# A change to a kernel

A Trainium2 kernel in Tile for eight cores. Each change is traced through the code before it is run; then its result is given, and at the end why.

## The inputs

From the reference program:

~~~python
kernel_name = 'mk_adaln_d1_jaxref_r4_ea7bb2'
~~~

The reference program's inputs, by name, type and shape, before any split over the cores:

~~~text
L0_attn_X: bfloat16 [2, 2048, 1024]
L0_attn_Wq: bfloat16 [1024, 1024]
L0_attn_Wk: bfloat16 [1024, 256]
L0_attn_Wv: bfloat16 [1024, 256]
L0_attn_Wo: bfloat16 [1024, 1024]
L0_ffn_W: bfloat16 [1024, 1024]
L0_ffn_b: bfloat16 [1024]
L0_ffn_A: bfloat16 [64, 1024]
L0_ffn_B: bfloat16 [1024, 64]
L0_ffn_gate_w: bfloat16 [4, 1024]
L0_ffn_gate_b: bfloat16 [4]
L0_c: bfloat16 [2, 1024]
L0_wmod: bfloat16 [1024, 6144]
~~~

## The kernel

This version passes the check below.

~~~python
import numpy as np
import ml_dtypes
from concourse import mybir
import concourse.bass as bass
from concourse.replica_groups import get_dma_mask_from_physical
from concourse.libnrt import logical_to_physical_core_id, CoreAddress
F32 = mybir.dt.float32
F16 = mybir.dt.float16
BF = mybir.dt.bfloat16
I32 = mybir.dt.int32
AF = mybir.ActivationFunctionType
ALU = mybir.AluOpType
AX = mybir.AxisListType
ET = mybir.EngineType
GROUP = [list(range(8))]
SCALE = float(1.0 / np.sqrt(np.float32(32.0)))
SHIFT = 60.0
NKM = 64
def wait(ns):
    return -ns
GAP = wait(1000)
UNIT = 64.0
DEN_OK = 1e30
BUDGET = {0: 800, 1: 650, 2: 650, 3: 650}
def input_shard_spec():
    return {}
def _tables():
    half = 16
    inv = 1.0 / (10000.0 ** (np.arange(half, dtype=np.float64) / half))
    pos = np.arange(2048, dtype=np.float64)
    ang = pos[:, None] * inv[None, :]
    cos, sin = np.cos(ang), np.sin(ang)
    kt = np.concatenate([cos, -sin, sin], axis=1).reshape(16, 128, 48).astype(np.float32)
    m = np.arange(128) % 16
    qc = cos[:, m].reshape(16, 128, 128).transpose(0, 2, 1)
    qs = sin[:, m].reshape(16, 128, 128).transpose(0, 2, 1)
    qt = np.stack([qc, qs], axis=2).astype(np.float16)
    return kt, qt
def _consts():
    ident = np.eye(128)
    rot = np.zeros((128, 128))
    for blk in range(4):
        for m in range(16):
            rot[blk * 32 + m + 16, blk * 32 + m] = -1.0
            rot[blk * 32 + m, blk * 32 + m + 16] = 1.0
    c16 = np.concatenate([ident, rot], axis=1).astype(np.float16)
    q = np.arange(128)[:, None]
    k = np.arange(128)[None, :]
    mask = np.where(k > q, -1e30, 0.0)
    kk, qq = np.arange(128)[:, None], np.arange(128)[None, :]
    tri = np.where(kk > qq, 0.0, 3e38)
    cbf = np.concatenate([ident, mask, tri], axis=1).astype(ml_dtypes.bfloat16)
    return c16, cbf
def kernel(tc, ins, outs):
    nc = tc.nc
    V, G, A, T = nc.vector, nc.gpsimd, nc.scalar, nc.tensor
    X = ins["L0_attn_X"]
    out = outs[0]
    kt_np, qt_np = _tables()
    c16_np, cbf_np = _consts()
    kt_d = nc.inline_tensor(kt_np, "ktab")
    qt_d = nc.inline_tensor(qt_np, "qtab")
    c16_d = nc.inline_tensor(c16_np, "c16")
    cbf_d = nc.inline_tensor(cbf_np, "cbf")
    CH = [(0, 0), (0, 1), (1, 0), (1, 1)]
    with tc.sbuf_pool(name="cst", bufs=1) as cp, tc.sbuf_pool(name="wrk", bufs=2) as wp, \
            tc.psum_pool(name="psS", bufs=2) as psS, tc.psum_pool(name="psO", bufs=1) as psO, \
            tc.psum_pool(name="psW", bufs=3) as psW, tc.manual_schedule():
        QC = 225
        def psw(shape, dt, name):
            return psW.tile(shape, dt, name=name, tag="W")
        pid = nc.sync.partition_id()
        c_raw = cp.tile([16, 128], BF, name="c_raw")
        A.dma_start(out=c_raw[:], in_=ins["L0_c"][:, :].rearrange("b (k f) -> (b k) f", f=128))
        c16 = cp.tile([128, 256], F16, name="c16t")
        A.dma_start(out=c16[:], in_=c16_d[:, :])
        xs = {i: cp.tile([128, 1024], BF, name=f"x{i}") for i in range(4)}
        def load_x(i):
            b, hf = CH[i]
            nc.sync.dma_start(out=xs[i][:], in_=X[b, bass.ds(hf * 1024 + pid * 128, 128), :])
        wm = cp.tile([128, 8, 6, 128], BF, name="wm")
        wmv = ins["L0_wmod"][:, :].rearrange("(k p) (s f) -> p k s f", p=128, s=6)
        def load_wm(s):
            nc.sync.dma_start(out=wm[:, :, s, :], in_=wmv[:, :, s, bass.ds(pid * 128, 128)])
        load_wm(0)
        load_wm(1)
        load_x(0)
        Wkv = cp.tile([128, 8, 512], BF, name="Wkv")
        nc.sync.dma_start(out=Wkv[:, :, 0:256], in_=ins["L0_attn_Wk"][:, :].rearrange("(k p) f -> p k f", p=128))
        Wq = cp.tile([128, 8, 1024], BF, name="Wq")
        ktab = {hf: cp.tile([128, 48], F32, name=f"ktab{hf}") for hf in range(2)}
        qtab = {hf: cp.tile([128, 2, 128], F16, name=f"qtab{hf}") for hf in range(2)}
        cbf = cp.tile([128, 384], BF, name="cbft")
        Wraw = cp.tile([128, 8, 1024], BF, name="Wraw")
        Wo = cp.tile([128, 8, 1024], BF, name="Wo")
        agr = cp.tile([68, 1024], BF, name="agr")
        Br = cp.tile([128, 8, 64], BF, name="Br")
        BT = cp.tile([65, 1024], BF, name="BT")
        gbrow = cp.tile([1, 68], BF, name="gbrow")
        def load_tab(hf):
            nc.sync.dma_start(out=ktab[hf][:], in_=kt_d[bass.ds(hf * 8 + pid, 1), :, :].rearrange("o p f -> (o p) f"))
            nc.sync.dma_start(out=qtab[hf][:], in_=qt_d[bass.ds(hf * 8 + pid, 1), :, :, :].rearrange("o p c t -> (o p) c t"))
        def load_first():
            G.memset(Wkv[0:1, 0:1, 256:257], 0.0)
            load_tab(0)
            nc.sync.dma_start(out=Wkv[:, :, 256:512], in_=ins["L0_attn_Wv"][:, :].rearrange("(k p) f -> p k f", p=128))
            wqv = ins["L0_attn_Wq"][:, :].rearrange("(k p) f -> p k f", p=128)
            G.memset(Wq[0:1, 0:1, 0:1], 0.0)
            for h in range(2):
                nc.sync.dma_start(out=Wq[:, :, h * 512:h * 512 + 512], in_=wqv[:, :, h * 512:h * 512 + 512])
            load_x(1)
            nc.sync.dma_start(out=cbf[:], in_=cbf_d[:, :])
            load_tab(1)
        wv_ = ins["L0_ffn_W"][:, :].rearrange("(k p) f -> p k f", p=128)
        def load_w():
            G.memset(Wraw[0:1, 0:4:2, 0:1], 0.0)
            for h in range(2):
                nc.sync.dma_start(out=Wraw[:, h * 2:h * 2 + 2, :], in_=wv_[:, h * 2:h * 2 + 2, :])
        def load_rest():
            def held(t):
                V.memset(t, 0.0)
            for i in (2, 3):
                held(xs[i][0:1, 0:1])
                load_x(i)
            for h in (2, 3):
                held(Wraw[0:1, h * 2, 0:1])
                nc.sync.dma_start(out=Wraw[:, h * 2:h * 2 + 2, :], in_=wv_[:, h * 2:h * 2 + 2, :])
            yield GAP
            fill.done.add("ldw")
            for s in (2, 3, 4, 5):
                held(wm[0:1, 0, s, 0:1])
                load_wm(s)
                yield GAP
            held(agr[0:1, 0:1])
            nc.sync.dma_start(out=agr[0:64, :], in_=ins["L0_ffn_A"][:, :])
            nc.sync.dma_start(out=agr[64:68, :], in_=ins["L0_ffn_gate_w"][:, :])
            nc.sync.dma_start(out=Br[:], in_=ins["L0_ffn_B"][:, :].rearrange("(k p) f -> p k f", p=128))
            nc.sync.dma_start(out=BT[64:65, :], in_=ins["L0_ffn_b"][:].unsqueeze(0))
            nc.sync.dma_start(out=gbrow[:, 64:68], in_=ins["L0_ffn_gate_b"][:].unsqueeze(0))
            yield GAP
            wo_ = ins["L0_attn_Wo"][:, :].rearrange("(k p) f -> p k f", p=128)
            for h in range(4):
                held(Wo[0:1, h * 2, 0:1])
                nc.sync.dma_start(out=Wo[:, h * 2:h * 2 + 2, :], in_=wo_[:, h * 2:h * 2 + 2, :])
                yield GAP
        id16 = c16[:, 0:128]
        rot16 = c16[:, 128:256]
        idbf = cbf[:, 0:128]
        mask128 = cbf[:, 128:256]
        maskbf = cbf[:, 128:128 + NKM]
        tri4 = cbf[:, 256:384].unsqueeze(1).to_broadcast([128, 4, 128])
        ones16 = cp.tile([128, 128], F16, name="ones16")
        V.memset(ones16[:], 1.0)
        V.memset(gbrow[:], 0.0)
        def warm(n):
            p = psw([128, 256], F32, "warm")
            for _ in range(2 * n):
                T.matmul(p[:], lhsT=ones16[:], rhs=c16[:], start=True, stop=True)
        QaB = [cp.tile([128, 2, 2, 512], F16, name=f"Qa{i}") for i in range(3)]
        KaB = [cp.tile([128, 2, 2048], F16, name=f"Ka{b}") for b in range(2)]
        send = cp.tile([128, 8, QC], F16, name="send")
        G.memset(send[:, :, 160:193], 0.0)
        G.memset(send[:, :, 160:161], UNIT)
        G.memset(send[:, :, 192:193], 1.0)
        def zero_q(i, p, eng):
            rows = slice(32 + 64 * p, 64 + 64 * p)
            zero(QaB[i][rows].rearrange("p u s t -> p (u s t)"), rows, eng)
        def zero_k(b, p, eng):
            rows = slice(64 - 64 * p, 128 - 64 * p)
            zero(KaB[b][rows, p, :], rows, eng)
        def zero(t, rows, eng):
            if eng is G:
                G.memset(t, 0.0)
            else:
                A.activation(t, ones16[rows, 0:1].to_broadcast([rows.stop - rows.start, 2048]), AF.Copy, scale=0.0)
        for p in range(2):
            zero_q(2, p, G)
        mhalf = cp.tile([128, 1], F32, name="mhalf")
        V.memset(mhalf[:], -0.5)
        fin = Wraw
        tmTs = cp.tile([65, 2, 128], F16, name="tmT")
        V.memset(tmTs[64:65, :, :], 1.0)
        def coll(dst, src, then=None, **kw):
            with tc.collective(replica_groups=GROUP, shared_outs=[dst], sems=1) as cc:
                (s,) = cc.sems
                n = cc.remote_dma_broadcast_einops(dst, src, remote_sem=s, **kw)
                if then:
                    then()
                cc.wait_inc(s, n, acquire=[dst])
        def half_stats(st, h, src):
            V.bn_stats(st[:, h, :], src)
        def ln_finish(st, src, nm, box):
            mv = wp.tile([128, 2], F32, name=f"mv{nm}", tag="mv")
            V.bn_aggr(mv[:], st[:])
            v = wp.tile([128, 1], F32, name=f"v{nm}", tag="v")
            V.tensor_scalar(v[:], mv[:, 1:2], 1e-5, None, op0=ALU.add)
            rstd = wp.tile([128, 1], F32, name=f"rstd{nm}", tag="rstd")
            G.tensor_tensor(rstd[:], v[:], mhalf[:], op=ALU.pow)
            yield wait(1500)
            xn = wp.tile([128, 1024], F16, name=f"xn{nm}", tag="xn")
            for h in range(2):
                hs = slice(h * 512, h * 512 + 512)
                V.tensor_scalar(xn[:, hs], src[:, hs], mv[:, 0:1], rstd[:], op0=ALU.subtract, op1=ALU.mult)
            box.append(xn)
        def normed(src, nm, box):
            st = wp.tile([128, 2, 6], F32, name=f"st{nm}", tag="st")
            for h in range(2):
                half_stats(st, h, src[:, h * 512:h * 512 + 512])
            yield from ln_finish(st, src, nm, box)
        def trans(xn, mod, sh_col, sc_col, nm, act=False):
            pT = psw([128, 8, 128], F16, f"pT{nm}")
            for k in range(8):
                T.transpose(pT[:, k, :], xn[:, k * 128:k * 128 + 128], id16)
            hT = wp.tile([128, 8, 128], F16, name=f"hT{nm}", tag="hT")
            for k in range(8):
                if k == 4:
                    yield 560
                    yield wait(900)
                if act and k % 2:
                    A.activation(hT[:, k, :], pT[:, k, :], AF.Identity, bias=mod[:, k, sh_col:sh_col + 1], scale=mod[:, k, sc_col:sc_col + 1])
                else:
                    V.tensor_scalar(hT[:, k, :], pT[:, k, :], mod[:, k, sc_col:sc_col + 1], mod[:, k, sh_col:sh_col + 1],
                                    op0=ALU.mult, op1=ALU.add)
            yield wait(1800)
            return hT
        e = cp.tile([16, 128], F32, name="e_c")
        A.activation(e[:], c_raw[:], AF.Exp, scale=-1.0)
        V.tensor_scalar(e[:], e[:], 1.0, None, op0=ALU.add)
        V.reciprocal(e[:], e[:])
        for p in range(2):
            zero_k(0, p, A)
            zero_q(0, p, A)
        for p in range(2):
            zero_q(1, p, A)
        sl = cp.tile([16, 128], F16, name="silu")
        V.tensor_tensor(sl[:], c_raw[:], e[:], op=ALU.mult)
        ps = psw([128, 16], F16, "ps_c")
        T.transpose(ps[:], sl[:], c16[0:16, 0:16])
        csT = cp.tile([128, 2, 8], F16, name="csT")
        V.tensor_copy(csT[:].rearrange("p b k -> p (b k)"), ps[:])
        def mod_mm(secs, name):
            p = psw([128, len(secs), 2], F32, name)
            for n, s in enumerate(secs):
                for k in range(8):
                    T.matmul(p[:, n, :], lhsT=wm[:, k, s, :], rhs=csT[:, :, k], start=(k == 0), stop=(k == 7))
            return p
        warm(3)
        pA = mod_mm((0, 1), "ps_modA")
        mA = cp.tile([128, 2, 2], F32, name="mA")
        V.tensor_copy(mA[:, 0, :], pA[:, 0, :])
        V.tensor_scalar(mA[:, 1, :], pA[:, 1, :], 1.0, None, op0=ALU.add)
        modA = cp.tile([128, 8, 4], F32, name="modA")
        def first_then():
            load_first()
        coll(modA[:], mA[:].rearrange("p s b -> p (s b)"), then=first_then, repeat="R p f -> S p R f")
        box0 = []
        for _ in normed(xs[0][:], "q0", box0):
            pass
        for p in range(2):
            zero_k(1, p, G)
        warm(11)
        modBt = cp.tile([128, 8, 8], F32, name="modB")
        def mod_b():
            pB = mod_mm((2, 3, 4, 5), "ps_modB")
            mB = cp.tile([128, 4, 2], F32, name="mB")
            V.tensor_copy(mB[:, 1, :], pB[:, 1, :])
            V.tensor_scalar(mB[:, 2, :], pB[:, 2, :], 1.0, None, op0=ALU.add)
            g = cp.tile([128, 2, 2], F32, name="g_raw")
            V.tensor_copy(g[:, 0, :], pB[:, 0, :])
            V.tensor_copy(g[:, 1, :], pB[:, 3, :])
            sg = cp.tile([128, 2, 2], F32, name="g_sg")
            V.tensor_scalar(sg[:], g[:], 0.0, 2.0, op0=ALU.is_ge, op1=ALU.mult)
            V.tensor_scalar(sg[:], sg[:], 1.0, None, op0=ALU.subtract)
            V.tensor_tensor(g[:], g[:], sg[:], op=ALU.mult)
            V.tensor_scalar(g[:], g[:], 0.25, None, op0=ALU.max)
            V.tensor_tensor(mB[:, 0, :], g[:, 0, :], sg[:, 0, :], op=ALU.mult)
            V.tensor_tensor(mB[:, 3, :], g[:, 1, :], sg[:, 1, :], op=ALU.mult)
            yield 800
            coll(modBt[:], mB[:].rearrange("p s b -> p (s b)"), repeat="R p f -> S p R f")
            yield GAP
        recv, Qa, Ka = {}, {}, {}
        def qkv(c, box=None):
            b, hf = CH[c]
            if box is None:
                box = []
                yield from normed(xs[c][:], f"q{c}", box)
                if c == 3:
                    Qa[c] = QaB[c % 3]
                    clear_max(c)
                yield wait(700)
            hT = yield from trans(box[0], modA, b, 2 + b, f"q{c}")
            if c == 0:
                warm(10)
            pk = psw([128, 512], F32, f"pkv{c}")
            for k in range(8):
                T.matmul(pk[:], lhsT=hT[:, k, :], rhs=Wkv[:, k, :], start=(k == 0), stop=(k == 7))
                if k % 2:
                    yield 526
            kk = wp.tile([128, 8, 32], F16, name=f"kk{c}", tag="kk", bufs=1)
            def copy(o, i):
                if c == 0:
                    A.activation(o, i, AF.Copy)
                else:
                    V.tensor_copy(o, i)
            copy(kk[:].rearrange("p h d -> p (h d)"), pk[:, 0:256])
            copy(send[:, :, 193:225], pk[:, 256:512].rearrange("p (h d) -> p h d", h=8))
            kr = wp.tile([128, 8, 32], F32, name=f"kr{c}", tag="kr", bufs=1)
            kr2 = wp.tile([128, 8, 32], F32, name=f"kr2{c}", tag="kr2", bufs=1)
            cosb = ktab[hf][:, 0:16].unsqueeze(1).to_broadcast([128, 8, 16])
            nsinb = ktab[hf][:, 16:32].unsqueeze(1).to_broadcast([128, 8, 16])
            sinb = ktab[hf][:, 32:48].unsqueeze(1).to_broadcast([128, 8, 16])
            V.tensor_tensor(kr[:, :, 0:16], kk[:, :, 0:16], cosb, op=ALU.mult)
            V.tensor_tensor(kr[:, :, 16:32], kk[:, :, 16:32], cosb, op=ALU.mult)
            V.tensor_tensor(kr2[:, :, 0:16], kk[:, :, 16:32], nsinb, op=ALU.mult)
            V.tensor_tensor(kr2[:, :, 16:32], kk[:, :, 0:16], sinb, op=ALU.mult)
            V.tensor_tensor(send[:, :, 128:160], kr[:], kr2[:], op=ALU.add)
            nj = 2 if c == 0 else 4
            cb_ = qtab[hf][:, 0, :].unsqueeze(1).to_broadcast([128, nj, 128])
            sb_ = qtab[hf][:, 1, :].unsqueeze(1).to_broadcast([128, nj, 128])
            qs = []
            def proj(g):
                pq = psw([128, nj, 128], F32, f"pq{c}{g}")
                for j in range(nj):
                    o = (g * nj + j) * 128
                    for k in range(8):
                        T.matmul(pq[:, j, :], lhsT=Wq[:, k, o:o + 128], rhs=hT[:, k, :], start=(k == 0), stop=(k == 7))
                    if j < nj - 1:
                        yield 540
                q16 = wp.tile([128, nj, 128], F16, name=f"q16{c}{g}", tag="q16")
                copy(q16[:], pq[:])
                qa = wp.tile([128, nj, 128], F16, name=f"qa{c}{g}", tag="qa")
                V.tensor_tensor(qa[:], q16[:], cb_, op=ALU.mult)
                qs.append((q16, qa))
                yield 540
            def rope(g):
                q16, qa = qs[g]
                pr = psw([128, nj, 128], F32, f"pr{c}{g}")
                T.matmul(pr[:].rearrange("p j t -> p (j t)"), lhsT=rot16, rhs=q16[:].rearrange("p j t -> p (j t)"), start=True, stop=True)
                qb = wp.tile([128, nj, 128], F16, name=f"qb{c}{g}", tag="qb", bufs=1)
                V.tensor_tensor(qb[:], pr[:], sb_, op=ALU.mult)
                V.tensor_tensor(send[:, g * nj:g * nj + nj, 0:128], qa[:], qb[:], op=ALU.add)
            yield from proj(0)
            for g in range(1, 8 // nj):
                it = proj(g)
                yield next(it)
                if nj == 4:
                    yield next(it)
                rope(g - 1)
                yield 263
                yield from it
            yield wait(1800)
            rope(8 // nj - 1)
            yield 263
            if c == 0:
                warm(10)
            recv[c] = cp.tile([128, 8, QC], F16, name=f"recv{c}")
            coll(recv[c][:], send[:], then=load_w if c == 0 else None, rearrange="R p S f -> S p R f")
        def unpack(c):
            b, hf = CH[c]
            r = recv[c]
            if hf == 0:
                Ka[b] = KaB[b]
            qa = Qa[c] = QaB[c % 3]
            base = hf * 1024
            def keys(q0, q1, on_act):
                pk = psw([128, q1 - q0, 128], F16, f"pka{c}{q0}")
                for q in range(q0, q1):
                    T.transpose(pk[0:64, q - q0, :], r[:, q, 128:192], id16)
                cols = slice(base + q0 * 128, base + q1 * 128)
                src = pk[0:64].rearrange("p q t -> p (q t)")
                if on_act:
                    A.activation(Ka[b][0:64, 0, cols], src, AF.Copy)
                else:
                    V.tensor_copy(Ka[b][0:64, 0, cols], src)
                return lambda: V.tensor_copy(Ka[b][64:128, 1, cols], Ka[b][0:64, 0, cols])
            if c == 0:
                keys(0, 1, False)()
                second = keys(1, 8, True)
                fill_queries(c, 0, 1)
                yield 600
                yield from row_max(c, 0)
                second()
                fill_queries(c, 1, 2)
                yield 1
                return
            second = keys(0, 8, False)
            fill_queries(c, 0, 2)
            yield 600
            second()
            yield wait(2500)
            yield from row_max(c, 0)
            yield from row_max(c, 1)
            yield wait(3000)
        def row_max(c, hb):
            b, hf = CH[c]
            qa = Qa[c]
            if True:
                mneg = wp.tile([128, 2, 2, 4], F32, name=f"mneg{c}{hb}", tag="mneg")
                for sl_ in range(2):
                    pm = psw([128, 4, 2, NKM], F32, f"pm{c}{hb}{sl_}")
                    for qq in range(4):
                        qb = hb * 4 + qq
                        masked = hf == 0 and qb * 128 < NKM
                        if masked:
                            T.matmul(pm[:, qq, :, :], lhsT=idbf, rhs=maskbf.unsqueeze(1).to_broadcast([128, 2, NKM]), start=True, stop=False)
                        T.matmul(pm[:, qq, :, :], lhsT=qa[:, hb, sl_, qq * 128:qq * 128 + 128], rhs=Ka[b][:, :, 0:NKM],
                                 start=not masked, stop=True)
                    V.tensor_reduce(mneg[:, :, sl_, :].rearrange("p a q -> p q a"), pm[:], axis=AX.X, op=ALU.max, negate=True)
                yield 600
                yield wait(2500)
                if c == 0 and hb == 0:
                    warm(5)
                put_max(c, hb, mneg)
                if c == 0 and hb == 0:
                    warm(12)
        def put_max(c, hb, mneg):
            m16 = wp.tile([128, 16], F16, name=f"m16{c}{hb}", tag="m16")
            V.tensor_scalar(m16[:], mneg[:].rearrange("p a b c -> p (a b c)"), 1.0 / UNIT, -SHIFT / SCALE / UNIT, op0=ALU.mult, op1=ALU.add)
            pt = psw([16, 128], F16, f"pmt{c}{hb}")
            T.transpose(pt[:], m16[:], id16)
            mt = wp.tile([16, 128], F16, name=f"mt{c}{hb}", tag="mt")
            V.tensor_copy(mt[:], pt[:])
            for p in range(2):
                nc.sync.dma_start(out=Qa[c][32 + 64 * p:33 + 64 * p, hb, :, :].rearrange("o s (q t) -> o (s q) t", t=128),
                                  in_=mt[8 * p:8 * p + 8, :])
        def fill_queries(c, u0, u1):
            for g in range(4):
                V.tensor_copy(Qa[c][64 * (g // 2):64 * (g // 2) + 32, u0:u1, g % 2, :].rearrange("p u (r t) -> p u r t", r=4),
                              recv[c][32 * g:32 * g + 32, u0 * 4:u1 * 4, 0:128].rearrange("p (u r) t -> p u r t", u=u1 - u0))
        def clear_max(c):
            for p in range(2):
                G.memset(Qa[c][32 + 64 * p:33 + 64 * p, :, :, :], 0.0)
        def true_max(c):
            b, hf = CH[c]
            for hb in range(2):
                mneg = wp.tile([128, 2, 2, 4], F32, name=f"tneg{c}{hb}", tag="mneg")
                for qq in range(4):
                    nk = (hf * 8 + hb * 4 + qq + 1) * 128
                    for p in range(2):
                        for sl_ in range(2):
                            for k0 in [*range(0, nk - 128, 512), nk - 128]:
                                w = 128 if k0 == nk - 128 else min(512, nk - 128 - k0)
                                pm = psw([128, 512], F32, f"tm{c}{hb}{qq}{p}{sl_}{k0}")
                                last = k0 + w == nk
                                T.matmul(pm[:, 0:w], lhsT=Qa[c][:, hb, sl_, qq * 128:qq * 128 + 128], rhs=Ka[b][:, p, k0:k0 + w],
                                         start=True, stop=not last)
                                if last:
                                    T.matmul(pm[:, 0:w], lhsT=idbf, rhs=mask128, start=False, stop=True)
                                m = mneg[:, p, sl_, qq:qq + 1]
                                if k0 == 0:
                                    V.tensor_reduce(m, pm[:, 0:w], axis=AX.X, op=ALU.max, negate=True)
                                else:
                                    t1 = wp.tile([128, 1], F32, name=f"t1{c}{hb}{qq}{p}{sl_}{k0}", tag="t1")
                                    V.tensor_reduce(t1[:], pm[:, 0:w], axis=AX.X, op=ALU.max, negate=True)
                                    V.tensor_tensor(m, m, t1[:], op=ALU.min)
                put_max(c, hb, mneg)
        WT = cp.tile([128, 8, 1024], BF, name="WT")
        AGT = cp.tile([128, 8, 68], BF, name="AGT")
        def prep_weights():
            for k in range(8):
                p = psw([128, 8, 128], BF, f"pw{k}")
                for o in range(8):
                    T.transpose(p[:, o, :], Wraw[:, o, k * 128:k * 128 + 128], idbf)
                A.activation(WT[:, k, :], p[:].rearrange("p o f -> p (o f)"), AF.Copy)
                yield 540
                yield GAP
        def prep_small():
            p = psw([128, 8, 68], BF, "pag")
            for k in range(8):
                T.transpose(p[:, k, :], agr[:, k * 128:k * 128 + 128], cbf[0:68, 0:68])
            V.tensor_copy(AGT[:], p[:])
            yield 300
            yield GAP
            p = psw([64, 1024], BF, "pbt")
            for k in range(8):
                T.transpose(p[:, k * 128:k * 128 + 128], Br[:, k, :], idbf)
            V.tensor_copy(BT[0:64, :], p[:])
            yield 540
            yield GAP
        gbc = {}
        wmf = wm[:].rearrange("p k s f -> p (k s f)").bitcast(F16)
        mod16 = cp.tile([128, 8, 8], F16, name="mod16")
        def gate_bc():
            V.tensor_copy(mod16[:], modBt[:])
            yield wait(500)
            for n, col in ((0, 0), (1, 6)):
                for b in range(2):
                    gt = gbc[n, b] = wmf[:, (n * 2 + b) * 1024:(n * 2 + b) * 1024 + 1024]
                    for h in range(2):
                        p = psw([128, 4, 128], F32, f"pg{n}{b}{h}")
                        for q in range(4):
                            T.matmul(p[:, q, :], lhsT=mod16[:, h * 4 + q, col + b:col + b + 1].to_broadcast([128, 128]), rhs=id16,
                                     start=True, stop=True)
                        V.tensor_copy(gt[:, h * 512:h * 512 + 512], p[:].rearrange("p q t -> p (q t)"))
                    yield 526
                    yield wait(1500)
        OTr = {}
        x1s = Wkv[:].rearrange("p k f -> p (k f)").bitcast(F32)
        def post(c, tail=False):
            b, hf = CH[c]
            ot = OTr[c]
            x1 = x1s[:, c % 2 * 1024:c % 2 * 1024 + 1024]
            st = wp.tile([128, 2, 6], F32, name=f"stp{c}", tag="st")
            for h in range(2):
                hs = slice(h * 512, h * 512 + 512)
                p = psw([128, 512], F32, f"px1{c}{h}")
                for j in range(8):
                    T.matmul(p[:], lhsT=ot[:, j, 0:128], rhs=Wo[:, j, hs], start=(j == 0), stop=(j == 7))
                    if j % 2:
                        yield 526
                V.tensor_tensor(x1[:, hs], p[:], gbc[0, b][:, hs], op=ALU.mult)
                V.tensor_tensor(x1[:, hs], x1[:, hs], xs[c][:, hs], op=ALU.add)
                half_stats(st, h, x1[:, hs])
            if tail:
                warm(12)
            yield wait(1500)
            box = []
            yield from ln_finish(st, x1, f"p{c}", box)
            yield wait(1000)
            hT = yield from trans(box[0], modBt, 2 + b, 4 + b, f"p{c}")
            fill.done.add(f"px{c}")
            tmT = tmTs[:, c % 2, :]
            ob = wp.tile([128, 1024], BF, name=f"ob{c}", tag="ob")
            obs[c] = ob
            pf = {}
            def ffn(h):
                pf[h] = psw([128, 512], F32, f"pf{c}{h}")
                for k in range(8):
                    T.matmul(pf[h][:], lhsT=hT[:, k, :], rhs=WT[:, k, h * 512:h * 512 + 512], start=(k == 0), stop=False)
                    if k % 2:
                        yield 526
            def ffn_end(h):
                hs = slice(h * 512, h * 512 + 512)
                T.matmul(pf[h][:], lhsT=tmT, rhs=BT[:, hs], start=False, stop=True)
                og = wp.tile([128, 512], F32, name=f"og{c}{h}", tag="og")
                V.tensor_tensor(og[:], pf[h][:], gbc[1, b][:, hs], op=ALU.mult)
                V.tensor_tensor(ob[:, hs], og[:], x1[:, hs], op=ALU.add)
            if tail:
                yield from ffn(0)
            tg = psw([128, 68], F32, f"tg{c}")
            T.matmul(tg[:], lhsT=ones16[0:1, :], rhs=gbrow[:], start=True, stop=False)
            for k in range(8):
                T.matmul(tg[:], lhsT=hT[:, k, :], rhs=AGT[:, k, :], start=False, stop=(k == 7))
            ts = wp.tile([128, 68], F32, name=f"ts{c}", tag="ts")
            V.tensor_copy(ts[:], tg[:])
            yield 320
            L = wp.tile([128, 3], F32, name=f"L{c}", tag="L")
            R_ = wp.tile([128, 3], F32, name=f"R{c}", tag="R")
            s = [ts[:, 64 + q:65 + q] for q in range(4)]
            V.tensor_copy(L[:, 0:1], s[0])
            V.tensor_copy(R_[:, 2:3], s[3])
            V.tensor_tensor(L[:, 1:2], s[0], s[1], op=ALU.max)
            V.tensor_tensor(R_[:, 1:2], s[2], s[3], op=ALU.max)
            V.tensor_tensor(L[:, 2:3], L[:, 1:2], s[2], op=ALU.max)
            V.tensor_tensor(R_[:, 0:1], R_[:, 1:2], s[1], op=ALU.max)
            V.tensor_tensor(L[:], L[:], R_[:], op=ALU.is_lt)
            tm = wp.tile([128, 64], F16, name=f"tm{c}", tag="tm")
            V.tensor_copy(tm[:, 0:8], ts[:, 0:8])
            for n, (a0, a1) in enumerate(((8, 16), (16, 32), (32, 64))):
                V.tensor_scalar(tm[:, a0:a1], ts[:, a0:a1], L[:, n:n + 1], None, op0=ALU.mult)
            yield from ffn(1 if tail else 0)
            pt = psw([64, 128], F16, f"ptm{c}")
            T.transpose(pt[:], tm[:], id16)
            V.tensor_copy(tmT[0:64, :], pt[:])
            yield 60
            if not tail:
                yield wait(1000)
            if tail:
                deliver_halves(c, ffn_end)
                return
            ffn_end(0)
            yield 263
            yield from ffn(1)
            ffn_end(1)
            yield 263
        obs = {}
        def to_rank0(dst, src):
            with tc.collective(replica_groups=GROUP, shared_outs=[fin[:]], sems=1, alternate_barrier_sems=True) as cc:
                (sm,) = cc.sems
                for arm in tc.SwitchCoreId([ET.Pool], n=128):
                    rank = arm.logical % 8
                    tgt = arm.logical - rank
                    def phys(l):
                        return logical_to_physical_core_id(l, arm.node_id_4)
                    ta = CoreAddress.from_physical(phys(tgt))
                    if rank:
                        mask = get_dma_mask_from_physical(int(arm) % 128, phys(tgt))
                        cc.remote_dma(dst(rank), src, remote_sem=sm, pid=ta.pnc, routing_id=ta.rid, dma_engine_mask=mask)
                    else:
                        cc.wait_entry_barrier(synchronizes=[fin[:]])
                        tot = 0
                        for q in range(1, 8):
                            tot += bin(get_dma_mask_from_physical(phys(tgt + q), phys(tgt))).count("1")
                        cc.wait_inc(sm, tot, acquire=[fin[:]])
        finh = [fin[:].rearrange("p r f -> p (r f)")[:, h * 4096:h * 4096 + 4096].rearrange("p (r f) -> p r f", r=8) for h in range(2)]
        def deliver_halves(c, make):
            b, hf = CH[c]
            base = hf * 1024
            with tc.collective(replica_groups=GROUP, shared_outs=[fin[:]], sems=2, alternate_barrier_sems=True) as cc:
                sm = cc.sems
                for h in range(2):
                    hs = slice(h * 512, h * 512 + 512)
                    make(h)
                    nc.sync.dma_start(out=out[b, base:base + 128, hs], in_=obs[c][:, hs])
                    for arm in tc.SwitchCoreId([ET.Pool], n=128):
                        rank = arm.logical % 8
                        tgt = arm.logical - rank
                        def phys(l):
                            return logical_to_physical_core_id(l, arm.node_id_4)
                        ta = CoreAddress.from_physical(phys(tgt))
                        if rank:
                            mask = get_dma_mask_from_physical(int(arm) % 128, phys(tgt))
                            cc.remote_dma(finh[h][:, rank, :], obs[c][:, hs], remote_sem=sm[h], pid=ta.pnc, routing_id=ta.rid,
                                          dma_engine_mask=mask)
                        else:
                            if h == 0:
                                cc.wait_entry_barrier(synchronizes=[fin[:]])
                            tot = 0
                            for q in range(1, 8):
                                tot += bin(get_dma_mask_from_physical(phys(tgt + q), phys(tgt))).count("1")
                            cc.wait_inc(sm[h], tot, acquire=[finh[h]])
                    nc.sync.dma_start(out=out[b, base + 128:base + 1024, hs].rearrange("(r p) f -> p r f", p=128), in_=finh[h][:, 1:8, :])
        def deliver(c):
            b, hf = CH[c]
            base = hf * 1024
            to_rank0(lambda rank: fin[:, rank, :], obs[c][:])
            nc.sync.dma_start(out=out[b, base:base + 128, :], in_=obs[c][:])
            nc.sync.dma_start(out=out[b, base + 128:base + 1024, :].rearrange("(r p) f -> p r f", p=128), in_=fin[:, 1:8, :])
            yield GAP
        class Fill:
            def __init__(self):
                self.live = []
                self.done = set()
                self.now = 0.0
                self.ready = {}
            def add(self, name, *gens):
                def chain():
                    for g in gens:
                        yield from g()
                self.live.append((name, chain()))
                self.ready[name] = self.now
            def step(self, budget):
                used = 0
                while used < budget:
                    for name, it in list(self.live):
                        if self.ready[name] > self.now:
                            continue
                        try:
                            got = next(it)
                        except StopIteration:
                            self.live.remove((name, it))
                            self.done.add(name); print("DONE", name, getattr(self,"n",None), int(self.now))
                            break
                        if got < 0:
                            self.ready[name] = self.now - got
                            continue
                        used += got
                        self.now += got
                        break
                    else:
                        break
                return used
            def drain(self, name):
                while name not in self.done:
                    if not self.step(400):
                        self.now += 200
        fill = Fill()
        ORDER = [0, 1, 2, 3]
        blocks = []
        for c in ORDER:
            b, hf = CH[c]
            for il in range(4):
                i = hf * 4 + il
                for kb in range(2 * i + 2):
                    blocks.append((c, il, kb, 2 * i + 2))
        Ss, OTs = {}, {}
        dmax = cp.tile([128, 2, 4, 1], F32, name="dmax")
        V.memset(dmax[:], 0.0)
        Ocur = [None]
        safe = [False]
        def emit_S(n, paired):
            c, il, kb, nkb = blocks[n]
            b, hf = CH[c]
            if il == 0 and kb == 0:
                fill.drain(f"un{c}")
            if c == 0 and il == 2 and kb == 0:
                fill.drain("in0b")
            lo = 128 if kb == nkb - 1 else 0
            S = psS.tile([128, 4, 256], F32, name=f"S{n}", tag="S")
            for p in range(2):
                rows = slice(64 * p, 64 * p + 64) if paired else slice(0, 128)
                T.matmul(S[:, 2 * p:2 * p + 2, lo:256], lhsT=Ka[b][rows, p, kb * 128:kb * 128 + 128],
                         rhs=Qa[c][rows, il // 2, :, (il % 2) * 256 + lo:(il % 2) * 256 + 256], start=True, stop=True)
            P = wp.tile([128, 4, 256], BF, name=f"P{n}", tag="P", bufs=5)
            A.activation(P[:, :, lo:256], S[:, :, lo:256], AF.Exp, scale=SCALE)
            if kb >= nkb - 2:
                V.tensor_tensor(P[:, :, lo:lo + 128], P[:, :, lo:lo + 128], tri4, op=ALU.min)
            Ss[n] = P
        def emit_PV(n):
            c, il, kb, nkb = blocks[n]
            b, hf = CH[c]
            P = Ss.pop(n)
            if kb == 0:
                Ocur[0] = psO.tile([128, 2, 4, 33], F32, name=f"O{n}", tag="O")
                if il == 0:
                    OTs[c] = wp.tile([128, 8, 129], F16, name=f"OT{c}{safe[0]}", tag="OT")
            O = Ocur[0]
            v = recv[b * 2 + kb // 8][:, kb % 8, 192:225]
            last = kb == nkb - 1
            for u in range(1 if last else 0, 2):
                for h in range(4):
                    T.matmul(O[:, u, h, :], lhsT=P[:, h, u * 128:u * 128 + 128], rhs=v,
                             start=(kb == 0 and u == 0 and h == 0), stop=(kb == nkb - 1 - (1 - u)), skip_group_check=True)
            if last:
                osb = wp.tile([128, 2, 4, 33], F32, name=f"osb{n}", tag="osb", bufs=1)
                V.tensor_copy(osb[:], O[:])
                if not safe[0]:
                    V.tensor_tensor(dmax[:], dmax[:], osb[:, :, :, 0:1], op=ALU.max)
                rc = wp.tile([128, 2, 4, 1], F32, name=f"rc{n}", tag="rc")
                V.reciprocal(rc[:], osb[:, :, :, 0:1])
                on = wp.tile([128, 2, 4, 32], F16, name=f"on{n}", tag="on")
                V.tensor_tensor(on[:], osb[:, :, :, 1:33], rc[:].to_broadcast([128, 2, 4, 32]), op=ALU.mult)
                return lambda: finish_q(c, il, on)
        def finish_q(c, il, on):
            pt = psw([128, 2, 128], F16, f"pon{c}{il}")
            for u in range(2):
                T.transpose(pt[:, u, :], on[:, u, :, :].rearrange("p h d -> p (h d)"), id16)
            V.tensor_copy(OTs[c][:, 2 * il:2 * il + 2, 0:128], pt[:])
            if il == 3:
                OTr[c] = wp.tile([128, 8, 129], F16, name=f"OTr{c}{safe[0]}", tag="OTr")
                if c == 3:
                    dm = wp.tile([128, 1], F32, name=f"dm{safe[0]}", tag="t1")
                    V.tensor_reduce(dm[:], dmax[:].rearrange("p a b c -> p (a b c)"), axis=AX.X, op=ALU.max)
                    V.tensor_scalar(OTs[c][:, :, 128], dm[:].to_broadcast([128, 8]), DEN_OK, None, op0=ALU.is_ge)
                else:
                    V.memset(OTs[c][:, :, 128:129], 0.0)
                coll(OTr[c][:], OTs[c][:], rearrange="R p S f -> S p R f")
        def need(*names):
            def g():
                while not all(n in fill.done for n in names):
                    yield wait(500)
            return g
        def send_O(c):
            def g():
                while c not in OTr:
                    yield wait(500)
                yield wait(5000)
            return g
        fill.add("in0", lambda: qkv(0, box0))
        fill.drain("in0")
        box1 = []
        pre1 = normed(xs[1][:], "q1", box1)
        next(pre1)
        un0 = unpack(0)
        next(un0)
        for _ in pre1:
            pass
        fill.add("un0", lambda: un0)
        fill.drain("un0")
        fill.add("in0b", lambda: row_max(0, 1))
        def pause(ns):
            return lambda: iter([wait(ns)])
        fill.add("q1", lambda: qkv(1, box1))
        fill.add("un1", need("q1"), pause(5000), lambda: unpack(1))
        fill.add("un2", need("q2"), pause(5000), lambda: unpack(2))
        fill.add("un3", need("q3"), pause(5000), lambda: unpack(3))
        fill.add("ld", need("in0b"), pause(2500), load_rest)
        fill.add("q2", need("q1"), lambda: qkv(2))
        fill.add("q3", need("q2"), lambda: qkv(3))
        fill.add("wt", need("ldw"), pause(4000), prep_weights)
        fill.add("gate", need("ld"), pause(6000), mod_b, prep_small, gate_bc)
        fill.add("post0", need("q3", "gate", "wt"), send_O(0), lambda: post(0))
        fill.add("out0", need("post0"), lambda: deliver(0))
        fill.add("post1", need("px0"), send_O(1), lambda: post(1))
        fill.add("out1", need("out0", "post1"), lambda: deliver(1))
        fill.add("post2", need("post0", "out0", "px1"), send_O(2), lambda: post(2))
        fill.add("out2", need("out1", "post2"), lambda: deliver(2))
        emit_S(0, False)
        deferred = []
        carry = 0.0
        paired = False
        recent = []
        todo = []
        hold = 0
        for n in range(len(blocks) + 2):
            start = fill.now; fill.n = (n, blocks[n] if n < len(blocks) else None)
            if n + 1 < len(blocks):
                emit_S(n + 1, paired)
            if n < len(blocks):
                carry = min(carry + BUDGET[blocks[n][0]], 900)
                got = fill.step(carry)
                carry -= got
                recent = (recent + [got])[-3:]
                paired = sum(recent) >= 600
            ready, deferred = [d for d in deferred if d[0] <= n], [d for d in deferred if d[0] > n]
            for _, d in ready:
                d()
            if hold:
                hold -= 1
            else:
                while todo:
                    m = todo.pop(0)
                    d = emit_PV(m)
                    if d:
                        deferred.append((n + 3, d))
                        hold = 1
                        break
            if n < len(blocks):
                todo.append(n)
            fill.now = max(start + 950, fill.now + 680)
        while todo:
            d = emit_PV(todo.pop(0))
            if d:
                deferred.append((0, d))
        for _, d in deferred:
            d()
        fill.drain("out2")
        warm(16)
        fill.add("post3", lambda: post(3, True))
        fill.drain("post3")
        fl = wp.tile([128, 1], F16, name="fl", tag="fl", bufs=1)
        V.tensor_reduce(fl[:], OTr[3][:, :, 128], axis=AX.X, op=ALU.max)
        pfl = psw([1, 1], F32, "pfl")
        T.matmul(pfl[:], lhsT=fl[:], rhs=ones16[:, 0:1], start=True, stop=True)
        fli = cp.tile([1, 1], I32, name="fli")
        V.tensor_copy(fli[:], pfl[:])
        unsafe = nc.values_load(fli[0:1, 0:1], min_val=0, max_val=128)
        safe[0] = True
        with tc.If(unsafe > 0):
            for c in ORDER:
                Qa[c] = QaB[c % 3]
                clear_max(c)
                fill_queries(c, 0, 2)
                true_max(c)
                for n in [n for n in range(len(blocks)) if blocks[n][0] == c]:
                    emit_S(n, False)
                    d = emit_PV(n)
                    if d:
                        d()
                for _ in post(c):
                    pass
                for _ in deliver(c):
                    pass
~~~

## The check

Each version is built for the chip and then run in the instruction-level simulator with its race detector on. The run must end, and the outputs must be finite and agree with the reference within bounds. A version can fail by a data race, a semaphore race, a deadlock, NaN or inf, wrong values, a read of memory that it has not written, or a refusal by the build. The simulator fills memory that was never written with NaN and refuses most reads of bytes that still belong to an earlier tile. Tile gives a tile its slot at its first write; tiles of one tag take their slots in the order in which the code first writes them, while other ready work may be reordered; a deadlock over slots is found when the kernel is built.

## Change 1, to the kernel above

~~~diff
--- before.py
+++ after.py
@@ -106,9 +106,9 @@
             nc.sync.dma_start(out=Wkv[:, :, 256:512], in_=ins["L0_attn_Wv"][:, :].rearrange("(k p) f -> p k f", p=128))
             wqv = ins["L0_attn_Wq"][:, :].rearrange("(k p) f -> p k f", p=128)
             G.memset(Wq[0:1, 0:1, 0:1], 0.0)
+            load_x(1)
             for h in range(2):
                 nc.sync.dma_start(out=Wq[:, :, h * 512:h * 512 + 512], in_=wqv[:, :, h * 512:h * 512 + 512])
-            load_x(1)
             nc.sync.dma_start(out=cbf[:], in_=cbf_d[:, :])
             load_tab(1)
         wv_ = ins["L0_ffn_W"][:, :].rearrange("(k p) f -> p k f", p=128)
@@ -279,7 +279,7 @@
             coll(modBt[:], mB[:].rearrange("p s b -> p (s b)"), repeat="R p f -> S p R f")
             yield GAP
         recv, Qa, Ka = {}, {}, {}
-        def qkv(c, box=None):
+        def qkv(c, box=None, side=None):
             b, hf = CH[c]
             if box is None:
                 box = []
@@ -296,24 +296,29 @@
                 T.matmul(pk[:], lhsT=hT[:, k, :], rhs=Wkv[:, k, :], start=(k == 0), stop=(k == 7))
                 if k % 2:
                     yield 526
-            kk = wp.tile([128, 8, 32], F16, name=f"kk{c}", tag="kk", bufs=1)
+            if side:
+                next(side)
             def copy(o, i):
                 if c == 0:
                     A.activation(o, i, AF.Copy)
                 else:
                     V.tensor_copy(o, i)
-            copy(kk[:].rearrange("p h d -> p (h d)"), pk[:, 0:256])
-            copy(send[:, :, 193:225], pk[:, 256:512].rearrange("p (h d) -> p h d", h=8))
-            kr = wp.tile([128, 8, 32], F32, name=f"kr{c}", tag="kr", bufs=1)
-            kr2 = wp.tile([128, 8, 32], F32, name=f"kr2{c}", tag="kr2", bufs=1)
-            cosb = ktab[hf][:, 0:16].unsqueeze(1).to_broadcast([128, 8, 16])
-            nsinb = ktab[hf][:, 16:32].unsqueeze(1).to_broadcast([128, 8, 16])
-            sinb = ktab[hf][:, 32:48].unsqueeze(1).to_broadcast([128, 8, 16])
-            V.tensor_tensor(kr[:, :, 0:16], kk[:, :, 0:16], cosb, op=ALU.mult)
-            V.tensor_tensor(kr[:, :, 16:32], kk[:, :, 16:32], cosb, op=ALU.mult)
-            V.tensor_tensor(kr2[:, :, 0:16], kk[:, :, 16:32], nsinb, op=ALU.mult)
-            V.tensor_tensor(kr2[:, :, 16:32], kk[:, :, 0:16], sinb, op=ALU.mult)
-            V.tensor_tensor(send[:, :, 128:160], kr[:], kr2[:], op=ALU.add)
+            def keys():
+                kk = wp.tile([128, 8, 32], F16, name=f"kk{c}", tag="kk", bufs=1)
+                copy(kk[:].rearrange("p h d -> p (h d)"), pk[:, 0:256])
+                copy(send[:, :, 193:225], pk[:, 256:512].rearrange("p (h d) -> p h d", h=8))
+                kr = wp.tile([128, 8, 32], F32, name=f"kr{c}", tag="kr", bufs=1)
+                kr2 = wp.tile([128, 8, 32], F32, name=f"kr2{c}", tag="kr2", bufs=1)
+                cosb = ktab[hf][:, 0:16].unsqueeze(1).to_broadcast([128, 8, 16])
+                nsinb = ktab[hf][:, 16:32].unsqueeze(1).to_broadcast([128, 8, 16])
+                sinb = ktab[hf][:, 32:48].unsqueeze(1).to_broadcast([128, 8, 16])
+                V.tensor_tensor(kr[:, :, 0:16], kk[:, :, 0:16], cosb, op=ALU.mult)
+                V.tensor_tensor(kr[:, :, 16:32], kk[:, :, 16:32], cosb, op=ALU.mult)
+                V.tensor_tensor(kr2[:, :, 0:16], kk[:, :, 16:32], nsinb, op=ALU.mult)
+                V.tensor_tensor(kr2[:, :, 16:32], kk[:, :, 0:16], sinb, op=ALU.mult)
+                V.tensor_tensor(send[:, :, 128:160], kr[:], kr2[:], op=ALU.add)
+            if c != 1:
+                keys()
             nj = 2 if c == 0 else 4
             cb_ = qtab[hf][:, 0, :].unsqueeze(1).to_broadcast([128, nj, 128])
             sb_ = qtab[hf][:, 1, :].unsqueeze(1).to_broadcast([128, nj, 128])
@@ -339,8 +344,16 @@
                 qb = wp.tile([128, nj, 128], F16, name=f"qb{c}{g}", tag="qb", bufs=1)
                 V.tensor_tensor(qb[:], pr[:], sb_, op=ALU.mult)
                 V.tensor_tensor(send[:, g * nj:g * nj + nj, 0:128], qa[:], qb[:], op=ALU.add)
-            yield from proj(0)
+            it = proj(0)
+            if c == 1:
+                for _ in range(3):
+                    yield next(it)
+                keys()
+            yield from it
             for g in range(1, 8 // nj):
+                if side and g == 2:
+                    for _ in side:
+                        pass
                 it = proj(g)
                 yield next(it)
                 if nj == 4:
@@ -351,8 +364,6 @@
             yield wait(1800)
             rope(8 // nj - 1)
             yield 263
-            if c == 0:
-                warm(10)
             recv[c] = cp.tile([128, 8, QC], F16, name=f"recv{c}")
             coll(recv[c][:], send[:], then=load_w if c == 0 else None, rearrange="R p S f -> S p R f")
         def unpack(c):
@@ -408,11 +419,7 @@
                     V.tensor_reduce(mneg[:, :, sl_, :].rearrange("p a q -> p q a"), pm[:], axis=AX.X, op=ALU.max, negate=True)
                 yield 600
                 yield wait(2500)
-                if c == 0 and hb == 0:
-                    warm(5)
                 put_max(c, hb, mneg)
-                if c == 0 and hb == 0:
-                    warm(12)
         def put_max(c, hb, mneg):
             m16 = wp.tile([128, 16], F16, name=f"m16{c}{hb}", tag="m16")
             V.tensor_scalar(m16[:], mneg[:].rearrange("p a b c -> p (a b c)"), 1.0 / UNIT, -SHIFT / SCALE / UNIT, op0=ALU.mult, op1=ALU.add)
@@ -746,21 +753,25 @@
                     yield wait(500)
                 yield wait(5000)
             return g
-        fill.add("in0", lambda: qkv(0, box0))
-        fill.drain("in0")
+        def take(g, ns):
+            while ns > 0:
+                ns -= max(next(g), 0)
         box1 = []
-        pre1 = normed(xs[1][:], "q1", box1)
-        next(pre1)
+        for _ in qkv(0, box0, normed(xs[1][:], "q1", box1)):
+            pass
+        q1 = qkv(1, box1)
+        take(q1, 560 + 4 * 526)
         un0 = unpack(0)
-        next(un0)
-        for _ in pre1:
+        take(un0, 1200)
+        take(q1, 3 * 540)
+        for _ in un0:
             pass
-        fill.add("un0", lambda: un0)
-        fill.drain("un0")
+        take(q1, 5 * 540)
+        fill.done.add("un0")
         fill.add("in0b", lambda: row_max(0, 1))
         def pause(ns):
             return lambda: iter([wait(ns)])
-        fill.add("q1", lambda: qkv(1, box1))
+        fill.add("q1", lambda: q1)
         fill.add("un1", need("q1"), pause(5000), lambda: unpack(1))
         fill.add("un2", need("q2"), pause(5000), lambda: unpack(2))
         fill.add("un3", need("q3"), pause(5000), lambda: unpack(3))
~~~

### Trace

1. Hunks in order.
 - `load_first`: `load_x(1)` moves ahead of the two Wq DMAs on the sync queue; buffers `xs[1]`, `Wq`.
 - `qkv` gains `side`, advanced once after the `pk` matmuls and exhausted at `g == 2`; tags st, mv, v, rstd, xn.
 - The K work becomes `keys()`, run late for `c == 1`; tags kk, kr, kr2, PSUM tile `pkv1`, buffer `send`.
 - `proj(0)` for `c == 1` is stepped three times before `keys()`.
 - Three groups of `warm` go; each took a W slot.
 - The prologue steps `qkv(1)` and `unpack(0)` by hand through `take`; `un0` enters `fill.done` directly, and the half-run `q1` goes to the filler.

2. Load order. `xs[1]` has one writer, `load_x(1)`, still before its reader `normed(xs[1][:], "q1", box1)`, which runs inside `qkv(0)`, after the collective whose `then=first_then` issues the loads. The `G.memset(Wq[0:1, 0:1, 0:1], 0.0)` still precedes both Wq DMAs. Nothing is lost.

3. Does `side` finish? For c=0, nj=2, so g runs 1, 2, 3. The first `next(side)` does the statistics and stops at `yield wait(1500)`; at g=2 the loop writes `xnq1` and appends it to `box1`. `qkv(1, box1)` reads `box[0]` later. xn has two slots: q0 and q1. This is sound.

4. W slots, three of them. `take(q1, 560 + 4 * 526)` = 2664: the yields 560, then the negative waits counted as 0, then four of 526, stop exactly at k=7. `pTq1` is finished; `pkv1` is live.
 `take(un0, 1200)`: `pka00`, `pka01`, two `pm` tiles, each evacuated before the next yield. Live: `pkv1` and at most two more.
 `take(q1, 3 * 540)`: `pq10` is opened. Live: `pkv1`, `pq10`.
 The rest of `un0`: `pmt00` is the third tile and is copied out at once by `V.tensor_copy(mt[:], pt[:])`. Three live, no fourth request.
 A strict ring would reach `pkv1` too early, but the kernel's tail already holds `pf[0]` while `tg`, `pf[1]` and `ptm` come, which a strict ring of three could not serve; slots come from a free pool. No cycle.

5. Is `send` overwritten while collective 0 still reads it? The part of `q1` before `un0` writes only hT and PSUM. The first writes to `send` are in `keys()`, after all of un0's VectorE work in program order, which is where the earlier version had them too. Tile orders the write behind the recorded read of `send[:]`. `hTq1` is one of two hT slots and un0 takes none.

6. Where does `q1` stand at the hand-over? `take(q1, 5 * 540)` = 2700: after `keys()`, yields 540 (end of proj(0)), 540, 540 (proj(1)), 263 (rope(0)), 540, 540. Remaining: 2160, 1620, 1080, 817, 277, -263. It stops at proj(1)'s last yield. Only `yield wait(1800)`, `rope(1)`, `yield 263` and the collective are left. Formerly all of `qkv(1)`, about 7500 units, lay in the filler. The chains that start after q1 therefore start much earlier.

7. What relies on that delay? `qkv(2)` reads `xs[2]` in `normed(xs[c][:], ...)`. The only writers of `xs[2]` are in `load_rest`: `held(xs[i][0:1, 0:1])` and `load_x(i)` for i in (2, 3). That is chain "ld", `need("in0b"), pause(2500), load_rest`. Chain "q2" has only `need("q1")`. Nothing names the load, so the order comes from the filler's clock.

8. Run the filler. `fill.now` is 0, since no drain ran before.
 n=0, budget 800: in0b yields 600, now 600; in0b then waits to 3100, q1 waits 1800 to 2400; the `need` chains poll to 1100. Now becomes max(950, 1280) = 1280.
 n=1: only polls, to 1780. Now 2230.
 n=2: q1 is due at 2400, so only polls, to 2730. Now 3180.
 n=3, budget 900: in0b (3100) resumes, runs `put_max` and ends: done. Next pass: q1 yields 263, now 3443. Next pass: q1 issues its collective and ends: done. Next pass, in list order: un1 enters its pause to 8443; un2 and un3 poll; ld finds in0b done and takes `pause(2500)`: ready at 5943. Then q2, ready since 2730, finds q1 done and enters `qkv(2)`.

9. At that point `qkv(2)` has box None and runs `normed(xs[2][:], "q2", box)`: two `V.bn_stats(st[:, h, :], src)` over all 1024 columns of `xs[2]`, then aggregation, and stops at wait(1500), ready 4943. No write of `xs[2]` has been issued; ld comes no earlier than 5943, two or more trips of `n` later.
 Could the scheduler put the load first? `tc.manual_schedule()` keeps the written order, and dependencies follow the order of tracing: the later memset and DMA are writes after a read, so they wait for the read.
 Could an earlier load serve? `load_x(0)` is at the top and `load_x(1)` in `load_first`; no other call exists before `load_rest`.
 The next resumption, at n=5 (now 5080), writes `xnq2` from the same `xs[2]`, still ahead of ld.

10. Check on the old timing. Previously q1 had roughly 7500 units plus several waits left after in0b started, at up to 900 per trip, so ld's 2500 pause ended well before q2 began. The gap was implicit, and the moved work removes it.

11. Other places, briefly. `clear_max(3)` zeroes rows of `QaB[0]`, also used by chunk 0, whose last S is emitted at n=18; q3's earlier start narrows this margin, and q2's 7510 units with its waits leave it close. It is later than step 9 in any case. The removed `warm` calls wrote only scratch PSUM and carried no wait any reader needs.

12. Ranking: step 9 is fixed by generator arithmetic and does not depend on hardware timing. VectorE is forecast to read `xs[2]` before any byte of it is written. That read should be refused before NaN spreads to an output.

Verdict before the run: it reads memory that it has not written, or goes out of bounds (chance of passing: 5 in 100).

### Result

The version read memory that it had not written, or went out of bounds.

~~~text
concourse.bass_interp.WorkerFailure: Worker process crashed during simulation: 1 (exit code 1), 2 (exit code 1), 3 (exit code 1), 4 (exit code 1), 5 (exit code 1), 6 (exit code 1), 7 (exit code 1), 8 (exit code 1)
Worker 1 raised RuntimeError: Attempt to read data for sbuf tensor x2_119 (id: 10) accessed memory that's uninitialized
(The other workers' errors are in this exception's `raised`, and on stderr.)
~~~

## Trying a fix

Steps 7 to 9 found it. The message's x2_119 is `xs[2]`, read by `normed` in `qkv(2)` before `load_rest` writes it; workers 1 to 8 all report a crash, with worker 1's text shown. The repair can name the load in chain "q2", which also covers `xs[3]` through "q3".

~~~diff
--- before.py
+++ after.py
@@ -777,5 +777,5 @@
         fill.add("un3", need("q3"), pause(5000), lambda: unpack(3))
         fill.add("ld", need("in0b"), pause(2500), load_rest)
-        fill.add("q2", need("q1"), lambda: qkv(2))
+        fill.add("q2", need("q1", "ldw"), lambda: qkv(2))
         fill.add("q3", need("q2"), lambda: qkv(3))
         fill.add("wt", need("ldw"), pause(4000), prep_weights)
~~~

"ldw" enters `fill.done` only after both x loads are traced, so the statistics follow their writer. By the filler's clock ld loads at n=6, "ldw" appears at n=8, and `qkv(2)` starts there. Its 7510 units at about 800 a trip put `clear_max(3)` beyond n=18, the last S of chunk 0. "ld" waits only on "in0b", so no cycle forms. The hand-stepped prologue's values remain untested and are the main risk. Chance of passing: 84 in 100.

The patched version passed the check.

The run confirms that naming the load in "q2" ends the refused read with all outputs in bounds; the patched version was not run on a chip. It cures the fault, with a little more order than needed: "ldw" also stands behind one `yield GAP` and two Wraw loads, so `qkv(2)` is traced from n=8, two trips after the x loads at n=6. The try's figure for `clear_max(3)` needs its waits: 7510 units at 800 a trip lead from n=8 only to about n=17, and it is the waits within `qkv(2)` and the 1500 before `clear_max(3)` that carry it past n=18. `clear_max(3)` still has no `need` on chunk 0's last S; its place after n=18 rests on the filler's clock.

## Why change 1 failed

Tile draws a dependency from the order of tracing, so a read traced before every write of its tile has nothing to wait for. Before change 1 the elapsed budget alone put the load first, because all of `qkv(1)` still lay in the filler; no `need` protected these lines. A chip would be harmed: chunk 2 would be normalised from stale SBUF bytes, with the load ordered after the read (not run).

The trace in hindsight. Steps 7 to 9 decided it, and their clock values hold when recounted: 3100, 3443 and 5943, with the read in the trip n=3.

Step 10's "roughly 7500 units" is the old remainder of q1: 560 + 4*526 + 4*540 + 263 + 4*540 + 263 = 7510.

Step 4 inferred the free pool of slots from the kernel's tail; the failing version got past building, so no slot deadlock was found. Step 11 left the `clear_max(3)` margin open. The patched version starts `qkv(2)` at n=8 instead of n=3, which also delays q3, and its values passed; the margin of the unpatched order was not tested.

To carry over. When work is moved out of a cooperative filler into a prologue, list every chain that its completion releases, and check that the load of each buffer those chains read is either traced before the chain can start or named in a `need`, not merely put earlier by elapsed budget.
